# A change to a kernel

A Trainium2 kernel in Tile. Each change is traced through the code before it is run; then its result is given, and at the end why.

## The inputs

The reference program's inputs, by name, type and shape:

~~~text
L0_attn_x: float32 [1, 2048, 256]
L0_attn_W_qkv: float32 [256, 768]
L0_attn_W_o: float32 [256, 256]
L0_ffn_w_gate_up: float32 [2048, 256]
L0_ffn_w_proj: float32 [256, 1024]
L1_attn_Wq: float32 [256, 256]
L1_attn_bq: float32 [256]
L1_attn_Wk: float32 [256, 256]
L1_attn_bk: float32 [256]
L1_attn_Wv: float32 [256, 256]
L1_attn_bv: float32 [256]
L1_attn_Wo: float32 [256, 256]
L1_attn_bo: float32 [256]
L1_ffn_w_gate: float32 [256, 1024]
L1_ffn_w_up: float32 [256, 1024]
L1_ffn_w_down: float32 [1024, 256]
~~~

## The kernel

This version passes the check below. Parts that the changes do not touch are left out, as marked.

~~~python
from collections import deque
from contextlib import ExitStack
import ml_dtypes
import numpy as np
import concourse.bass as bass
import concourse.tile as tile
from concourse import mybir
from concourse._compat import with_exitstack
from concourse.masks import make_identity
F32 = mybir.dt.float32
BF16 = mybir.dt.bfloat16
AF = mybir.ActivationFunctionType
ALU = mybir.AluOpType
AX = mybir.AxisListType
PSUM = bass.MemoryType.PSUM
P = 128
S = 2048
E = 256
DC = E // P
H = 16
D = E // H
SLOT = 32
G = 4
F = 1024
FC = F // P
CH = 512
NCH = S // CH
T = CH // P
ORDER = (1, 2, 3, 0)
HALF = 64
MASK = -1.0e30
RB = D
RM = D + 1
@with_exitstack
def macaron_kernel(ctx: ExitStack, tc: tile.TileContext, a, out):
    nc = tc.nc
    cpool = ctx.enter_context(tc.tile_pool(name="const", bufs=1))
    wpool = ctx.enter_context(tc.tile_pool(name="weights", bufs=1))
    xpool = ctx.enter_context(tc.tile_pool(name="x", bufs=1))
    ps2 = ctx.enter_context(tc.tile_pool(name="ps2", bufs=2, space=PSUM))
    ps3 = ctx.enter_context(tc.tile_pool(name="ps3", bufs=3, space=PSUM))
    ps1 = ctx.enter_context(tc.tile_pool(name="ps1", bufs=1, space=PSUM))
    def ps_pair(name):
        return ps2.tile([P, 2, CH], F32, tag="pair", name=name)
    def ps_one(name):
        return ps3.tile([P, CH], F32, tag="one", name=name)
    def ps_acc(name):
        return ps1.tile([P, CH], F32, tag="acc", name=name)
# ... lines 49 to 58 left out
    xs = [xpool.tile([P, DC, CH], F32, tag=f"x{c}", name=f"x{c}") for c in range(NCH)]
    xns = [xpool.tile([P, DC, CH], F32, tag=f"xn{c}", name=f"xn{c}") for c in range(NCH)]
    def load_x(c, engine):
        engine.dma_start(
            out=xs[c], in_=a["xT"][:, c * CH : (c + 1) * CH].rearrange("(dc p) s -> p dc s", p=P)
        )
    ident = cpool.tile([P, P], F32, name="ident")
    make_identity(nc, ident)
    mask_w = cpool.tile([P, CH], BF16, name="mask_w")
# ... lines 68 to 72 left out
    half_m = cpool.tile([P, P], BF16, name="half_m")
# ... lines 74 to 76 left out
    mean_m = cpool.tile([P, P], F32, name="mean_m")
    nc.vector.memset(mean_m, 1.0 / E)
    ones_m = cpool.tile([P, P], F32, name="ones_m")
    nc.vector.memset(ones_m, 1.0)
    eps_ln = cpool.tile([P, 1], F32, name="eps_ln")
    nc.vector.memset(eps_ln, 1e-5)
    eps_rms = cpool.tile([P, 1], F32, name="eps_rms")
    nc.vector.memset(eps_rms, 4 * float(np.finfo(np.float32).eps))
    lpool = ctx.enter_context(tc.tile_pool(name="ln", bufs=1))
    ffn0_scope = ExitStack()
    w0pool = ffn0_scope.enter_context(tc.tile_pool(name="weights0", bufs=1, side="right"))
    wgu0 = w0pool.tile([P, DC, 2 * F], BF16, name="wgu0")
    wp0 = w0pool.tile([P, FC, E], BF16, name="wp0")
    slope4 = w0pool.tile([P, H], F32, name="slope4")
    base4 = w0pool.tile([P, NCH, H], F32, name="base4")
    alibi = w0pool.tile([P, H, T * NCH], F32, name="alibi")
    jcol = w0pool.tile([P, S // P], F32, name="jcol")
    block_of = w0pool.tile([P, P], BF16, name="block_of")
    later_block = w0pool.tile([P, P], BF16, name="later_block")
    raw_scope = ExitStack()
    rp = raw_scope.enter_context(tc.tile_pool(name="quant_raw", bufs=6))
    qp = raw_scope.enter_context(tc.tile_pool(name="quant", bufs=3))
    def quantize(i):
        if i < 4 * DC:
            n, dc = (0, 2, 1, 3)[i // DC], i % DC
            raw = rp.tile([P, 512], F32, tag="raw", name=f"raw{i}")
# ... lines 103 to 106 left out
        else:
            n = i - 4 * DC
            raw = rp.tile([P, 2, E], F32, tag="raw", name=f"raw{i}")
# ... lines 110 to 115 left out
        aw = qp.tile([P, 512], BF16, tag="aw", bufs=4, name=f"aw{i}")
        nc.scalar.activation(aw, raw, AF.Abs)
        sg = qp.tile([P, 512], BF16, tag="sg", bufs=4, name=f"sg{i}")
# ... lines 119 to 123 left out
        sc = qp.tile([P, 512], BF16, tag="sc", name=f"sc{i}")
        nc.vector.tensor_scalar(sc, ps, 1.0 / 64.0, 1e-8, ALU.mult, ALU.max)
        big = qp.tile([P, 512], BF16, tag="big", name=f"big{i}")
        nc.vector.scalar_tensor_tensor(big, sc, 257.0 / 512.0, aw, ALU.mult, ALU.is_lt)
        df = qp.tile([P, 512], BF16, tag="df", name=f"df{i}")
        nc.vector.tensor_tensor(df, sc, aw, ALU.subtract)
        q = qp.tile([P, 512], BF16, tag="q", name=f"q{i}")
        nc.vector.tensor_tensor(q, big, sg, ALU.mult)
        wh = qp.tile([P, 512], BF16, tag="wh", name=f"wh{i}")
# ... lines 133 to 135 left out
    def load_attn(layer):
        wqkv = wpool.tile([P, DC, 3 * E], F32, tag="wqkv", name=f"wqkv{layer}")
        nc.sync.dma_start(out=wqkv, in_=a[f"w_qkv{layer}"].rearrange("(dc p) f -> p dc f", p=P))
        wo = wpool.tile([P, G // 2, E], F32, tag="wo", name=f"wo{layer}")
        nc.sync.dma_start(out=wo, in_=a[f"w_o{layer}"].rearrange("(q p) d -> p q d", p=P))
        return wqkv, wo
    background = deque()
    held = deque()
    pending = [0] * NCH
    def draw(work):
        while work and next(work[0], "end") == "end":
            work.popleft()
    def pull():
        for work in list(background)[:2]:
            if next(work, "end") == "end":
                background.remove(work)
    def ready(c):
        while pending[c]:
            pull()
    def root(ps, eps, scale, name):
        tt = lpool.tile([P, CH // SLOT, SLOT], F32, tag="tt", name=f"tt_{name}")
        nc.vector.transpose(tt.rearrange("p b s -> p (b s)"), ps)
        r = lpool.tile([P, CH // SLOT], F32, tag="r", bufs=3, name=f"r_{name}")
        nc.scalar.activation(r, tt[:, :, 0], AF.Sqrt, bias=eps, scale=scale)
        return r
    def spread(r, pool, bufs, name):
        nc.vector.reciprocal(r, r)
        sd = pool.tile([P, CH], F32, tag="sd", bufs=bufs, name=f"sd_{name}")
        nc.vector.transpose(
            sd.rearrange("p (b s) -> p b s", s=SLOT),
            r.unsqueeze(2).to_broadcast([P, CH // SLOT, SLOT]),
        )
        return sd
    def high(t):
        t = t.bitcast(BF16)
        return t.rearrange(
            "p a (n two) -> p a n two" if len(t.shape) == 3 else "p (n two) -> p n two", two=2
        )[..., 1]
    def low(t):
        t = t.bitcast(BF16)
        return t.rearrange(
            "p a (n two) -> p a n two" if len(t.shape) == 3 else "p (n two) -> p n two", two=2
        )[..., 0]
    def split(c, hp, name):
        xn = xns[c]
        mid = hp.tile([P, DC, CH], F32, tag="xmid", bufs=2, name=f"xm_{name}")
        nc.vector.tensor_tensor(mid, xn, high(xn), ALU.subtract)
        nc.vector.tensor_tensor(low(xn), mid, high(mid), ALU.subtract)
        return high(xn), high(mid), low(xn)
    def layernorm(c, name):
        pending[c] += 1
        def pieces():
            x, xn = xs[c], xns[c]
            s = lpool.tile([P, CH], F32, tag="s", bufs=2, name=f"s_{name}")
            nc.gpsimd.tensor_tensor(s, x[:, 0, :], x[:, 1, :], ALU.add)
            yield
            yield
            pm = ps_one(f"pm_{name}")
            nc.tensor.matmul(pm, lhsT=mean_m, rhs=s, start=True, stop=True)
            xc = lpool.tile([P, DC, CH], F32, tag="xc", bufs=2, name=f"xc_{name}")
            nc.vector.tensor_tensor(
                xc, x, pm.unsqueeze(1).to_broadcast([P, DC, CH]), ALU.subtract
            )
            nc.scalar.activation(xn, xc, AF.Square)
            v = lpool.tile([P, CH], F32, tag="s", bufs=2, name=f"v_{name}")
            nc.gpsimd.tensor_tensor(v, xn[:, 0, :], xn[:, 1, :], ALU.add)
            yield
            yield
            pv = ps_one(f"pv_{name}")
            nc.tensor.matmul(pv, lhsT=mean_m, rhs=v, start=True, stop=True)
            r = root(pv, eps_ln, 1.0, f"ln_{name}")
            yield
            sd = spread(r, lpool, 2, f"ln_{name}")
            for dc in range(DC):
                nc.gpsimd.tensor_tensor(xn[:, dc, :], xc[:, dc, :], sd, ALU.mult)
            pending[c] -= 1
            yield
        return pieces()
    def gate_up(xn, wgu, f, name):
        pg = ps_pair(f"pg_{name}")
        for half in range(2):
            for dc in range(DC):
                nc.tensor.matmul(
                    pg[:, half, :],
                    lhsT=wgu[:, dc, half * F + f * P : half * F + (f + 1) * P],
                    rhs=xn[:, dc, :],
                    start=dc == 0,
                    stop=dc == DC - 1,
                )
        return pg
    def down(po, h, w, dc, fs):
        for f in fs:
            nc.tensor.matmul(
                po,
                lhsT=w[:, f, dc * P : (dc + 1) * P],
                rhs=h[:, f, :],
                start=f == 0,
                stop=f == FC - 1,
            )
# ... lines 235 to 247 left out
    def member(pg, to, hp, name):
        sl = hp.tile([P, CH], F32, tag="sl", bufs=2, name=f"sl_{name}")
        nc.scalar.activation(sl, pg[:, 0, :], AF.Silu)
        nc.vector.tensor_tensor(to, sl, pg[:, 1, :], ALU.mult)
    def steps0(c, xp, h, hp, name):
        ss = hp.tile([P, CH], F32, tag="ss", bufs=2, name=f"ss_{name}")
        mids = [hp.tile([P, 4, CH], F32, tag="hr", bufs=4, name=f"hm_{name}_{q}") for q in range(2)]
        def last_part(f):
            m = mids[f // 4][:, f % 4, :]
            nc.vector.tensor_tensor(low(h[:, f, :]), m, high(m), ALU.subtract)
        for f in range(FC):
# ... lines 259 to 263 left out
            else:
                sq = hp.tile([P, CH], F32, tag="sq", bufs=2, name=f"sq_{name}_{f}")
# ... lines 266 to 274 left out
    def tail0(c, ss, parts, hp, name):
# ... lines 276 to 281 left out
        for dc in range(DC):
# ... lines 283 to 292 left out
            y = hp.tile([P, CH], F32, tag="y", bufs=1, name=f"y_{name}_{dc}")
# ... lines 294 to 296 left out
    def steps1(c, h, hp, name, sparse):
        for q in range(FC // 4):
            hr = hp.tile([P, 4, CH], F32, tag="hr", bufs=4, name=f"hr_{name}_{q}")
            for r in range(4):
                f = 4 * q + r
                member(gate_up(xns[c], w1[0], f, f"{name}_{f}"), hr[:, r, :], hp, f"{name}_{f}")
                if r == 3:
                    sparse.append(sparsify(h[:, 4 * q : 4 * q + 4, :], hr, hp, f"{name}_{q}"))
                yield
    def sparsify(h, hr, hp, name):
        ab = h
        nc.scalar.activation(ab, hr, AF.Abs)
        ge = hp.tile([P, 6, CH], BF16, tag="ge", bufs=1, name=f"ge_{name}")
        at = 0
# ... lines 311 to 321 left out
        ct = hp.tile([P, 4, CH], BF16, tag="ct", bufs=2, name=f"ct_{name}")
# ... lines 323 to 337 left out
    def tail1(c, h, name, at_end):
        pos = [ps_acc(f"po_{name}_0"), ps_one(f"po_{name}_1")]
        for fs in (range(FC // 2), range(FC // 2, FC)) if at_end else (range(FC),):
            for dc in range(DC):
                down(pos[dc], h, w1[1], dc, fs)
                if fs[-1] == FC - 1:
                    nc.vector.scalar_tensor_tensor(
                        xs[c][:, dc, :], pos[dc], 0.5, xs[c][:, dc, :], ALU.mult, ALU.add
                    )
                yield
    def feed_forwards(stages):
        with tc.tile_pool(name=f"ffn_{stages[0][1]}", bufs=1) as hp:
            tail = None
            sparse = deque()
            xp = None
            for s, (kind, stage, order) in enumerate(stages):
                for at, c in enumerate(order):
                    ready(c)
                    name = f"{stage}_{c}"
                    h = hp.tile([P, FC, CH], F32, tag="h", bufs=2, name=f"h_{name}")
                    if kind == 0:
                        work = steps0(c, xp or split(c, hp, name), h, hp, name)
                        xp = None
                    else:
                        work = steps1(c, h, hp, name, sparse)
                    for f in range(FC):
                        next(work)
                        quantize_on()
                        pull()
                        if tail and f in tail[0]:
                            next(tail[1])
                            if f == tail[0][-1]:
                                tail[2]()
                                tail = None
                        draw(sparse)
                        quantize_on()
                        if kind == 0 and f >= FC - 2 and not xp and at + 1 < NCH:
                            b = order[at + 1]
                            if not pending[b]:
                                xp = split(b, hp, f"{stage}_{b}")
                    def done(c=c, s=s):
                        if s == len(stages) - 1:
                            ending(c, stages[s][1])
                        else:
                            background.append(layernorm(c, f"{stages[s + 1][1]}_{c}"))
                    if kind == 0:
                        try:
                            next(work)
                        except StopIteration as end:
                            tail = ((0, 1, 2, 3), tail0(c, *end.value, hp, name), done)
                    else:
                        last = s == len(stages) - 1 and c == order[-1]
                        tail = ((4, 5), tail1(c, h, name, last), done)
            for k, _ in enumerate(tail[1]):
                while k == 1 and sparse:
                    draw(sparse)
            tail[2]()
    def attention(layer, following):
        wqkv, wo = attn_w[layer]
        VW = D + 1
        with ExitStack() as st:
            kv = st.enter_context(tc.tile_pool(name=f"kv{layer}", bufs=1))
            ap = st.enter_context(tc.tile_pool(name=f"at{layer}", bufs=2))
            kT = [
                kv.tile([P, G, CH], F32, tag=f"kT{c}", name=f"kT{layer}_{c}") for c in range(NCH)
            ]
            va = [
                kv.tile([P, T, H * VW + SLOT - VW], F32, tag=f"va{c}", name=f"va{layer}_{c}")
                for c in range(NCH)
            ]
            qtok = [kv.tile([P, H, SLOT], F32, tag=f"qt{i}", name=f"qt{layer}_{i}") for i in range(2)]
            ktok = [kv.tile([P, H, SLOT], F32, tag=f"kt{i}", name=f"kt{layer}_{i}") for i in range(2)]
            more_q = [
                kv.tile([P, T, 4, SLOT], F32, tag=f"mq{i}", name=f"mq{layer}_{i}") for i in range(2)
            ]
            for i in range(2):
                nc.gpsimd.memset(ktok[i], 0.0)
                nc.gpsimd.memset(ktok[i][:, :, RM : RM + 1], 1.0)
            nc.gpsimd.memset(va[0], 1.0)
            for i in range(2):
                nc.gpsimd.memset(qtok[i], 0.0)
                if layer == 0:
                    nc.gpsimd.tensor_copy(qtok[i][:, :, RB], slope4)
            nc.gpsimd.memset(va[1], 1.0)
            for i in range(2):
                nc.gpsimd.memset(more_q[i], 0.0)
            nc.gpsimd.memset(va[2], 1.0)
            nc.gpsimd.memset(va[3], 1.0)
            acc = ps_acc(f"pav{layer}")
            qTs = {}
            qMs = {}
            zts = {}
            zs = {}
            def project(c, t, lo, hi):
                pp = ps_one(f"pp{layer}_{c}_{t}_{lo}")[:, 0 : hi - lo]
                for dc in range(DC):
                    nc.tensor.matmul(
                        pp,
                        lhsT=xns[c][:, dc, t * P : (t + 1) * P],
                        rhs=wqkv[:, dc, lo:hi],
                        start=dc == 0,
                        stop=dc == DC - 1,
                    )
                return pp
            def rotate(pp, lo, tt, to, name):
                raw = ap.tile([P, H, D], F32, tag="rr", bufs=2, name=f"rr{name}")
                nc.vector.tensor_tensor(
                    raw,
                    pp.rearrange("p (h d) -> p h d", d=D),
                    b_qkv[:, lo : lo + E].rearrange("p (h d) -> p h d", d=D),
                    ALU.add,
                )
                turned = ap.tile([P, H, D], F32, tag="rs", bufs=1, name=f"rs{name}")
                for o in range(2):
                    nc.gpsimd.tensor_tensor(
                        turned[:, :, o::2],
                        raw[:, :, 1 - o :: 2],
                        sin_t[:, tt, o::2].unsqueeze(1).to_broadcast([P, H, D // 2]),
                        ALU.mult,
                    )
                nc.vector.tensor_tensor(
                    raw, raw, cos_t[:, tt, :].unsqueeze(1).to_broadcast([P, H, D]), ALU.mult
                )
                nc.gpsimd.tensor_tensor(to, raw, turned, ALU.add)
            def turn(tok, to, name):
                pt = ps_one(f"pt{name}").rearrange("p (g s) -> p g s", g=G)
                for g in range(G):
                    nc.tensor.transpose(
                        pt[:, g, :],
                        tok[:, 4 * g : 4 * g + 4, :].rearrange("p h s -> p (h s)"),
                        ident,
                    )
                nc.scalar.copy(to, pt)
            def prep_kv(c):
                ready(c)
                for t in range(T):
                    tt = c * T + t
                    kt = ktok[tt % 2]
                    pp = project(c, t, E, 3 * E)
                    vs = va[c][:, t, 0 : H * VW].rearrange("p (h d) -> p h d", d=VW)[:, :, 0:D]
                    pv = pp[:, E : 2 * E].rearrange("p (h d) -> p h d", d=D)
                    if layer == 0:
                        nc.gpsimd.tensor_copy(
                            kt[:, :, RB], jcol[:, tt : tt + 1].to_broadcast([P, H])
                        )
                        nc.scalar.copy(
                            kt[:, :, 0:D], pp[:, 0:E].rearrange("p (h d) -> p h d", d=D)
                        )
                        nc.scalar.copy(vs, pv)
                    else:
                        rotate(pp[:, 0:E], E, tt, kt[:, :, 0:D], f"k{tt}")
                        nc.vector.tensor_tensor(
                            vs,
                            pv,
                            b_qkv[:, 2 * E :].rearrange("p (h d) -> p h d", d=D),
                            ALU.add,
                        )
                    yield
                    if t > 0:
                        turn(ktok[(tt - 1) % 2], kT[c][:, :, (t - 1) * P : t * P], f"k{layer}_{tt - 1}")
                        yield
                turn(kt, kT[c][:, :, (T - 1) * P :], f"k{layer}_{tt}")
                done.add(("kv", c))
                yield
            def prep_q(c):
                ready(c)
                qT = ap.tile([P, G, CH], F32, tag="qT", bufs=2, name=f"qT{layer}_{c}")
                qTs[c] = qT
                for t in range(T):
                    tt = c * T + t
                    qt = qtok[tt % 2]
                    pp = project(c, t, 0, E)
                    if layer == 0:
                        nc.scalar.copy(qt[:, :, 0:D], pp.rearrange("p (h d) -> p h d", d=D))
                    else:
                        rotate(pp, 0, tt, qt[:, :, 0:D], f"q{tt}")
                    yield
                    if t > 0:
                        turn(qtok[(tt - 1) % 2], qT[:, :, (t - 1) * P : t * P], f"q{layer}_{tt - 1}")
                        yield
                turn(qt, qT[:, :, (T - 1) * P :], f"q{layer}_{tt}")
                done.add(("q", c))
                yield
            mxs = {}
            def mx_unit(n, t, kc, slots):
                c, g = divmod(n, G)
                if n not in mxs:
                    mxs[n] = ap.tile([P, T, 4, NCH], F32, tag="mx", name=f"mx{layer}_{n}")
                mx = mxs[n]
                w = (t + 1) * P if kc == c else CH
                for hh in slots:
                    r0 = hh * SLOT
                    pq = ps_one(f"pq{layer}_{n}_{t}_{kc}_{hh}")[:, 0:w]
                    for m in range(0, P, HALF):
                        nc.tensor.matmul(
                            pq[m : m + HALF, :],
                            lhsT=qTs[c][r0 : r0 + SLOT, g, t * P + m : t * P + m + HALF],
                            rhs=kT[kc][r0 : r0 + SLOT, g, 0:w],
                            start=True,
                            stop=True,
                        )
                    to = mx[:, t, hh, kc : kc + 1]
                    if kc < c:
                        nc.vector.tensor_reduce(to, pq, AX.X, ALU.max)
                    else:
                        junk = ap.tile(
                            [P, CH], BF16, tag="junk", bufs=1, name=f"jk{layer}_{n}_{t}_{hh}"
                        )
                        nc.vector.tensor_tensor_reduce(
                            out=junk[:, 0:w],
                            in0=pq,
                            in1=mask_w[:, CH - w : CH],
                            scale=1.0,
                            scalar=MASK,
                            op0=ALU.add,
                            op1=ALU.max,
                            accum_out=to,
                        )
            def mx_end(n, k):
                c, g = divmod(n, G)
                hs = slice(4 * g, 4 * g + 4)
                mq = more_q[k % 2]
                neg = ap.tile([P, T, 4], F32, tag="neg", name=f"neg{layer}_{n}")
                nc.vector.tensor_reduce(
                    neg, mxs.pop(n)[:, :, :, 0 : c + 1], AX.X, ALU.max, negate=True
                )
                if layer == 0:
                    nc.gpsimd.tensor_tensor(
                        mq[:, :, :, RM],
                        neg,
                        base4[:, c, hs].unsqueeze(1).to_broadcast([P, T, 4]),
                        ALU.add,
                    )
                    nc.gpsimd.tensor_scalar(
                        mq[:, :, :, RB],
                        slope4[:, hs].unsqueeze(1).to_broadcast([P, T, 4]),
                        -1.0,
                        None,
                        ALU.mult,
                    )
                else:
                    nc.gpsimd.tensor_copy(mq[:, :, :, RM], neg)
            def mx_turn(n, k):
                c, g = divmod(n, G)
                pt = ps_one(f"ptm{layer}_{n}")
                for t in range(T):
                    nc.tensor.transpose(
                        pt[:, t * P : (t + 1) * P],
                        more_q[k % 2][:, t, :, :].rearrange("p h s -> p (h s)"),
                        ident,
                    )
                qM = ap.tile([P, CH], F32, tag="qM", bufs=2, name=f"qM{layer}_{n}")
                nc.vector.tensor_tensor(qM, pt, qTs[c][:, g, :], ALU.add)
                qMs[n] = qM
            def st_pair(n, kb, hp):
                c, g = divmod(n, G)
                kc, t = divmod(kb, T)
                lo = t * P if kc == c else 0
                ps = ps_pair(f"pst{layer}_{n}_{kb}_{hp}")
                for i in range(2):
                    r0 = (2 * hp + i) * SLOT
                    for m in range(0, P, HALF):
                        nc.tensor.matmul(
                            ps[m : m + HALF, i, lo:CH],
                            lhsT=kT[kc][r0 : r0 + SLOT, g, t * P + m : t * P + m + HALF],
                            rhs=qMs[n][r0 : r0 + SLOT, lo:CH],
                            start=True,
                            stop=not (layer == 0 and kc == c),
                        )
                return ps
            def exp_pair(n, kb, hp, ps):
                c, g = divmod(n, G)
                kc, t = divmod(kb, T)
                lo = t * P if kc == c else 0
                if layer == 0 and kc == c:
                    for i in range(2):
                        r0 = (2 * hp + i) * SLOT
                        for m in range(0, P, HALF):
                            nc.tensor.matmul(
                                ps[m : m + HALF, i, lo : lo + P],
                                lhsT=block_of[r0 : r0 + SLOT, m : m + HALF],
                                rhs=later_block[r0 : r0 + SLOT, :],
                                start=False,
                                stop=True,
                            )
                pT = ap.tile([P, 2, CH], F32, tag="pT", bufs=5, name=f"pT{layer}_{n}_{kb}_{hp}")
                if layer == 0:
                    off = kb - c * T + (NCH - 1) * T
                    for i in range(2):
                        h = 4 * g + 2 * hp + i
                        nc.scalar.activation(
                            pT[:, i, lo:CH],
                            ps[:, i, lo:CH],
                            AF.Exp,
                            bias=alibi[:, h, off : off + 1],
                            scale=0.25,
                        )
                else:
                    nc.scalar.activation(pT[:, :, lo:CH], ps[:, :, lo:CH], AF.Exp, scale=0.25)
                if kc == c:
                    nc.gpsimd.affine_select(
                        out=pT[:, :, lo : lo + P],
                        in_=pT[:, :, lo : lo + P],
                        compare_op=ALU.is_ge,
                        fill=0.0,
                        base=0,
                        pattern=[[0, 2], [1, P]],
                        channel_multiplier=-1,
                    )
                return pT
            def av_part(n, kb, pTs, part):
                c, g = divmod(n, G)
                kc, t = divmod(kb, T)
                lo = t * P if kc == c else 0
                mid = (lo + CH) // 2 if CH - lo > CH // 2 else CH
                a, b = ((lo, mid), (mid, CH))[part]
                if a < b:
                    for hh in range(4):
                        v0 = (4 * g + hh) * VW
                        nc.tensor.matmul(
                            acc[hh * SLOT : (hh + 1) * SLOT, a:b],
                            lhsT=va[kc][:, t, v0 : v0 + SLOT],
                            rhs=pTs[hh // 2][:, hh % 2, a:b],
                            start=kb == 0 and part == 0,
                            stop=kb == (c + 1) * T - 1,
                            skip_group_check=True,
                        )
                if part == 0 and kc == c:
                    divide(n, t)
            def divide(n, t):
                c, g = divmod(n, G)
                q, r = divmod(g, 2)
                if (c, q) not in zts:
                    zts[c, q] = ap.tile(
                        [P, CH // SLOT, SLOT], F32, tag="zt", name=f"zt{layer}_{c}_{q}"
                    )
                yt = ap.tile([P, P // SLOT, SLOT], F32, tag="yt", bufs=3, name=f"yt{layer}_{n}_{t}")
# ... lines 675 to 677 left out
                rd = ap.tile([P, P // SLOT], F32, tag="rd", bufs=3, name=f"rd{layer}_{n}_{t}")
# ... lines 679 to 685 left out
            def turn_back(c, q):
                if q == 0:
                    zs[c] = ap.tile([P, G // 2, CH], F32, tag="z", bufs=1, name=f"z{layer}_{c}")
                nc.vector.transpose(zs[c][:, q, :], zts.pop((c, q)).rearrange("p b s -> p (b s)"))
# ... lines 690 to 715 left out
            LEAD = 3
            maxima = {}
            def put(slot, k, t, kc):
                maxima.setdefault(max(slot, -1), []).append((groups[k], k, t, kc))
            c0 = ORDER[0]
# ... lines 721 to 735 left out
            now = [0]
            def at(steps, fn, *args):
                later.append((now[0] + steps, fn, args))
            def run_due(all_of=False):
                while True:
                    due = [x for x in later if all_of or x[0] <= now[0]]
                    if not due:
                        return
                    later.remove(due[0])
                    due[0][1](*due[0][2])
            done = set()
            preps = deque()
            def step():
                draw(preps)
            def need(*what):
                while what not in done:
                    assert preps, what
                    step()
            left = {}
            for units in maxima.values():
                for u in units:
                    left[u[0]] = left.get(u[0], 0) + 1
            def mx_next(unit, heads):
                n, k, t, kc = unit
                need("q", n // G)
                need("kv", kc)
                mx_unit(n, t, kc, heads)
                if 3 in heads:
                    left[n] -= 1
                    if not left[n]:
                        mx_end(n, k)
                        at(1, mx_turn, n, k)
            preps.extend((prep_kv(0), prep_q(c0)))
            need("q", c0)
            preps.extend(prep_kv(c) for c in range(1, c0 + 1))
            for unit in maxima[-1]:
# ... lines 772 to 777 left out
            last = None
            def turned(n):
                if n % 2 == 1:
                    c, q = divmod(n // 2, G // 2)
                    at(2, turn_back, c, q)
                    if q == G // 2 - 1:
                        for dc in range(DC):
                            at(3 + dc, output, c, dc)
            for i, (n, kb) in enumerate(slots):
                c = n // G
                if kb == 0 and n % G == 0:
                    j = ORDER.index(c) + 1
                    if j < NCH:
                        if ORDER[j] > c:
                            preps.append(prep_kv(ORDER[j]))
                        preps.append(prep_q(ORDER[j]))
                if n not in qMs:
                    run_due(all_of=True)
                units = maxima.get(i, [])
                pTs = [None, None]
                ps = st_pair(n, kb, 1)
                if units:
                    mx_next(units[0], (0, 1))
                pTs[1] = exp_pair(n, kb, 1, ps)
                if last:
                    av_part(*last, 0)
# ... lines 804 to 806 left out
                pTs[0] = exp_pair(n, kb, 0, ps)
                if last:
                    av_part(*last, 1)
                    if last[0] != n:
# ... lines 811 to 826 left out
    def ending(c, stage):
        if stage == "f3":
            nc.sync.dma_start(
                out=out[:, c * CH : (c + 1) * CH].rearrange("(dc p) s -> p dc s", p=P), in_=xs[c]
            )
        else:
            background.append(layernorm(c, f"after_{stage}_{c}"))
    def quantizer():
        tiles = [quantize(i) for i in range(6 * DC)]
        for i in range(3):
            next(tiles[i])
        for i, q in enumerate(tiles):
            next(q)
            if i + 3 < len(tiles):
                next(tiles[i + 3])
            yield
            next(q)
            yield
    quants = quantizer()
    def quantize_on():
        next(quants, None)
    load_x(0, nc.scalar)
    begin = layernorm(0, "f0_0")
    for k in range(6):
        next(begin)
        if k in (0, 2, 4, 5):
            next(quants)
            next(quants)
    for c in range(1, NCH):
        load_x(c, nc.scalar)
        background.append(layernorm(c, f"f0_{c}"))
    for t, k in (
        (slope4, "slope4"), (base4, "base4"), (alibi, "alibi"), (jcol, "jcol"),
        (block_of, "block_of"), (later_block, "later_block"),
    ):
        nc.gpsimd.dma_start(out=t, in_=a[k])
    attn_w = {0: load_attn(0)}
    w1 = None
    feed_forwards([(0, "f0", range(NCH))])
    raw_scope.close()
    attention(0, "f1")
    attn_w[1] = load_attn(1)
    w1pool = ctx.enter_context(tc.tile_pool(name="weights1", bufs=1))
    wgu1 = w1pool.tile([P, DC, 2 * F], F32, name="wgu1")
    nc.sync.dma_start(out=wgu1, in_=a["w_gu1"].rearrange("(dc p) f -> p dc f", p=P))
    wd1 = w1pool.tile([P, FC, E], F32, name="wd1")
    nc.sync.dma_start(out=wd1, in_=a["w_d1"].rearrange("(fc p) d -> p fc d", p=P))
    w1 = (wgu1, wd1)
    cos_t = w1pool.tile([P, S // P, D], F32, name="cos_t")
    sin_t = w1pool.tile([P, S // P, D], F32, name="sin_t")
    b_qkv = w1pool.tile([P, 3 * E], F32, name="b_qkv")
    b_o = w1pool.tile([P, DC], F32, name="b_o")
    for t, k in ((cos_t, "cos"), (sin_t, "sin"), (b_qkv, "b_qkv1"), (b_o, "b_o1")):
        nc.sync.dma_start(out=t, in_=a[k])
    feed_forwards([(0, "f1", ORDER), (1, "f2", (1, 2, 0, 3))])
    ffn0_scope.close()
    attention(1, "f3")
    feed_forwards([(1, "f3", ORDER)])
def _constants():
    f32 = np.float32
    slopes = (2.0 ** (-8.0 / np.arange(1, H + 1))).astype(f32)
# ... lines 888 to 892 left out
    angles = np.arange(S, dtype=f32)[:, None] * theta[None, :]
    sign = np.tile(np.array([-1.0, 1.0], f32), D // 2)
    b = np.arange(P)[:, None] % SLOT
    block = np.arange(P)[None, :] // SLOT
    block_of = (b == block).astype(ml_dtypes.bfloat16)
    later_block = np.where((b > block) & (b < P // SLOT), f32(MASK), f32(0))
    def by_tile(v):
        return np.ascontiguousarray(v.reshape(S // P, P, D).transpose(1, 0, 2))
    return {
        "block_of": block_of,
        "later_block": later_block.astype(ml_dtypes.bfloat16),
        "slope4": np.tile(4 * slopes, (P, 1)),
        "base4": np.tile((4 * slopes)[None, :] * base[:, None], (P, 1, 1)),
        "alibi": np.ascontiguousarray(slopes[None, :, None] * rel),
        "jcol": np.ascontiguousarray(np.arange(S, dtype=f32).reshape(S // P, P).T),
        "cos": by_tile(np.cos(angles)),
        "sin": by_tile(np.sin(angles) * sign),
    }
def _pairs(w):
    return w.reshape(G // 2, 2, 4, D, -1).transpose(0, 2, 1, 3, 4).reshape(H * D, -1)
def kernel(**inputs):
    import concourse.bacc as _bacc
# ... lines 915 to 918 left out
    def grouped(w):
        return w.reshape(FC // 4, P, 4, -1).transpose(0, 2, 1, 3).reshape(F, -1)
    arrays = {
# ... lines 922 to 929 left out
        "w_d1": grouped(v["L1_ffn_w_down"]),
        "w_qkv1": np.concatenate(
            [v["L1_attn_Wq"].T, v["L1_attn_Wk"].T, v["L1_attn_Wv"].T], axis=1
        ),
        "b_qkv1": np.tile(
            np.concatenate([v["L1_attn_bq"], v["L1_attn_bk"], v["L1_attn_bv"]]), (P, 1)
        ),
        "w_o1": _pairs(v["L1_attn_Wo"].T),
        "b_o1": v["L1_attn_bo"].reshape(DC, P).T,
    }
    arrays.update(_constants())
    arrays = {f"in_{k}": np.ascontiguousarray(x) for k, x in arrays.items()}
    nc = _bacc.Bacc("TRN2", target_bir_lowering=False, num_devices=1)
    args = {
        k[3:]: nc.dram_tensor(k, x.shape, _mybir.dt.from_np(x.dtype), kind="ExternalInput").ap()
        for k, x in arrays.items()
    }
    out = nc.dram_tensor("out_dram", (E, S), F32, kind="ExternalOutput").ap()
# ... lines 948 to 952 left out
~~~

## The check

Each version is built for the chip and then run in the instruction-level simulator with its race detector on. The run must end, and the outputs must be finite and agree with the reference within bounds. A version can fail by a data race, a semaphore race, a deadlock, NaN or inf, wrong values, a read of memory that it has not written, or a refusal by the build. The simulator fills memory that was never written with NaN and refuses most reads of bytes that still belong to an earlier tile. Tile gives a tile its slot at its first write; tiles of one tag take their slots in the order in which the code first writes them, while other ready work may be reordered; a deadlock over slots is found when the kernel is built. The race detector takes semaphore waits and drains, with what follows from them, as order. Queue order serves between TensorE's matmuls and transposes, except in the row-tile case below; on another engine it does not order a compute instruction's write after an earlier compute instruction's read, whatever the distance. It also counts as data races, when nothing orders them, two engines on one PSUM bank and 32-partition quadrant, reads included; two matmuls from different row tiles of one tiling mode into one bank and quadrant; and two Pool instructions in which different Q7 cores both read or both write the same 16 partitions, the cores being counted from each operand's start partition. A wait on an engine's compute instruction covers its earlier compute instructions. Most reads of SBUF or PSUM bytes last written under another tensor's name are refused, padding included.

## Change 1, to the kernel above

~~~diff
--- before.py
+++ after.py
@@ -90,7 +90,6 @@
     slope4 = w0pool.tile([P, H], F32, name="slope4")
     base4 = w0pool.tile([P, NCH, H], F32, name="base4")
     alibi = w0pool.tile([P, H, T * NCH], F32, name="alibi")
-    jcol = w0pool.tile([P, S // P], F32, name="jcol")
     block_of = w0pool.tile([P, P], BF16, name="block_of")
     later_block = w0pool.tile([P, P], BF16, name="later_block")
     raw_scope = ExitStack()
@@ -405,119 +404,109 @@
                 kv.tile([P, T, H * VW + SLOT - VW], F32, tag=f"va{c}", name=f"va{layer}_{c}")
                 for c in range(NCH)
             ]
-            qtok = [kv.tile([P, H, SLOT], F32, tag=f"qt{i}", name=f"qt{layer}_{i}") for i in range(2)]
-            ktok = [kv.tile([P, H, SLOT], F32, tag=f"kt{i}", name=f"kt{layer}_{i}") for i in range(2)]
+            qTs = [kv.tile([P, G, CH], F32, tag=f"qT{i}", name=f"qT{layer}_{i}") for i in range(2)]
             more_q = [
                 kv.tile([P, T, 4, SLOT], F32, tag=f"mq{i}", name=f"mq{layer}_{i}") for i in range(2)
             ]
-            for i in range(2):
-                nc.gpsimd.memset(ktok[i], 0.0)
-                nc.gpsimd.memset(ktok[i][:, :, RM : RM + 1], 1.0)
-            nc.gpsimd.memset(va[0], 1.0)
-            for i in range(2):
-                nc.gpsimd.memset(qtok[i], 0.0)
-                if layer == 0:
-                    nc.gpsimd.tensor_copy(qtok[i][:, :, RB], slope4)
-            nc.gpsimd.memset(va[1], 1.0)
-            for i in range(2):
-                nc.gpsimd.memset(more_q[i], 0.0)
+            for i in range(NCH):
+                (nc.vector if i < 2 else nc.gpsimd).memset(kT[i], 0.0)
+                if i < 2:
+                    (nc.gpsimd if i else nc.vector).memset(qTs[i], 0.0)
+                for s in range(4):
+                    nc.sync.dma_start(
+                        out=kT[i][s * SLOT + RB : s * SLOT + RM + 1, :, :],
+                        in_=a["k_rows"][:, i * CH : (i + 1) * CH]
+                        .unsqueeze(1)
+                        .to_broadcast([2, G, CH]),
+                    )
+                    if layer == 0 and i < 2:
+                        nc.sync.dma_start(
+                            out=qTs[i][s * SLOT + RB : s * SLOT + RB + 1, :, :],
+                            in_=a["q_rows"][s : s + 1, :, :],
+                        )
+                if i < 2:
+                    nc.gpsimd.memset(va[i], 1.0)
+                    nc.gpsimd.memset(more_q[i], 0.0)
             nc.gpsimd.memset(va[2], 1.0)
             nc.gpsimd.memset(va[3], 1.0)
             acc = ps_acc(f"pav{layer}")
-            qTs = {}
             qMs = {}
+            def q_of(c):
+                return qTs[ORDER.index(c) % 2]
             zts = {}
             zs = {}
-            def project(c, t, lo, hi):
-                pp = ps_one(f"pp{layer}_{c}_{t}_{lo}")[:, 0 : hi - lo]
-                for dc in range(DC):
-                    nc.tensor.matmul(
-                        pp,
-                        lhsT=xns[c][:, dc, t * P : (t + 1) * P],
-                        rhs=wqkv[:, dc, lo:hi],
-                        start=dc == 0,
-                        stop=dc == DC - 1,
-                    )
-                return pp
-            def rotate(pp, lo, tt, to, name):
-                raw = ap.tile([P, H, D], F32, tag="rr", bufs=2, name=f"rr{name}")
-                nc.vector.tensor_tensor(
-                    raw,
-                    pp.rearrange("p (h d) -> p h d", d=D),
-                    b_qkv[:, lo : lo + E].rearrange("p (h d) -> p h d", d=D),
-                    ALU.add,
-                )
-                turned = ap.tile([P, H, D], F32, tag="rs", bufs=1, name=f"rs{name}")
-                for o in range(2):
-                    nc.gpsimd.tensor_tensor(
-                        turned[:, :, o::2],
-                        raw[:, :, 1 - o :: 2],
-                        sin_t[:, tt, o::2].unsqueeze(1).to_broadcast([P, H, D // 2]),
-                        ALU.mult,
-                    )
-                nc.vector.tensor_tensor(
-                    raw, raw, cos_t[:, tt, :].unsqueeze(1).to_broadcast([P, H, D]), ALU.mult
-                )
-                nc.gpsimd.tensor_tensor(to, raw, turned, ALU.add)
-            def turn(tok, to, name):
-                pt = ps_one(f"pt{name}").rearrange("p (g s) -> p g s", g=G)
-                for g in range(G):
-                    nc.tensor.transpose(
-                        pt[:, g, :],
-                        tok[:, 4 * g : 4 * g + 4, :].rearrange("p h s -> p (h s)"),
-                        ident,
-                    )
-                nc.scalar.copy(to, pt)
-            def prep_kv(c):
+            def prep_qk(c, what, to):
                 ready(c)
-                for t in range(T):
-                    tt = c * T + t
-                    kt = ktok[tt % 2]
-                    pp = project(c, t, E, 3 * E)
-                    vs = va[c][:, t, 0 : H * VW].rearrange("p (h d) -> p h d", d=VW)[:, :, 0:D]
-                    pv = pp[:, E : 2 * E].rearrange("p (h d) -> p h d", d=D)
+                at = 0 if what == "q" else DC
+                dn = ap.tile([P, DC, CH], F32, tag="dn", bufs=2, name=f"dn{layer}_{what}{c}")
+                for i in range(DC):
+                    pp = ps_one(f"pp{layer}_{what}{c}_{i}")
+                    for dc in range(DC):
+                        nc.tensor.matmul(
+                            pp,
+                            lhsT=wqkv[:, dc, (at + i) * P : (at + i + 1) * P],
+                            rhs=xns[c][:, dc, :],
+                            start=dc == 0,
+                            stop=dc == DC - 1,
+                        )
                     if layer == 0:
-                        nc.gpsimd.tensor_copy(
-                            kt[:, :, RB], jcol[:, tt : tt + 1].to_broadcast([P, H])
+                        nc.scalar.copy(dn[:, i, :], pp)
+                    else:
+                        nc.scalar.activation(
+                            dn[:, i, :], pp, AF.Identity, bias=b_qk[:, at + i : at + i + 1]
                         )
-                        nc.scalar.copy(
-                            kt[:, :, 0:D], pp[:, 0:E].rearrange("p (h d) -> p h d", d=D)
+                    if i == 0:
+                        yield
+                if layer == 1:
+                    sw = ap.tile([P, DC, CH], F32, tag="sw", bufs=1, name=f"sw_{what}{c}")
+                    for o in range(2):
+                        nc.sync.dma_start(out=sw[o::2, :, :], in_=dn[1 - o :: 2, :, :])
+                    if c not in turns:
+                        turns[c] = ap.tile([P, 2, CH], F32, tag="cs", bufs=1, name=f"cs_{what}{c}")
+                        nc.sync.dma_start(
+                            out=turns[c], in_=a["cos_sin"][:, :, c * CH : (c + 1) * CH]
                         )
-                        nc.scalar.copy(vs, pv)
-                    else:
-                        rotate(pp[:, 0:E], E, tt, kt[:, :, 0:D], f"k{tt}")
-                        nc.vector.tensor_tensor(
-                            vs,
-                            pv,
-                            b_qkv[:, 2 * E :].rearrange("p (h d) -> p h d", d=D),
-                            ALU.add,
-                        )
+                    cs = turns[c]
                     yield
-                    if t > 0:
-                        turn(ktok[(tt - 1) % 2], kT[c][:, :, (t - 1) * P : t * P], f"k{layer}_{tt - 1}")
-                        yield
-                turn(kt, kT[c][:, :, (T - 1) * P :], f"k{layer}_{tt}")
-                done.add(("kv", c))
+                    nc.vector.tensor_tensor(
+                        dn, dn, cs[:, 0:1, :].to_broadcast([P, DC, CH]), ALU.mult
+                    )
+                    for i in range(DC):
+                        nc.gpsimd.tensor_tensor(sw[:, i, :], sw[:, i, :], cs[:, 1, :], ALU.mult)
+                    yield
+                    nc.vector.tensor_tensor(dn, dn, sw, ALU.add)
+                for u in range(P // D):
+                    b, s = divmod(u, 4)
+                    nc.sync.dma_start(
+                        out=to[s * SLOT : s * SLOT + D, b::2, :], in_=dn[u * D : (u + 1) * D, :, :]
+                    )
+                done.add((what, c))
                 yield
-            def prep_q(c):
+            def prep_v(c):
                 ready(c)
-                qT = ap.tile([P, G, CH], F32, tag="qT", bufs=2, name=f"qT{layer}_{c}")
-                qTs[c] = qT
-                for t in range(T):
-                    tt = c * T + t
-                    qt = qtok[tt % 2]
-                    pp = project(c, t, 0, E)
-                    if layer == 0:
-                        nc.scalar.copy(qt[:, :, 0:D], pp.rearrange("p (h d) -> p h d", d=D))
-                    else:
-                        rotate(pp, 0, tt, qt[:, :, 0:D], f"q{tt}")
+                for t in range(0, T, 2):
+                    pp = ps_one(f"pv{layer}_{c}_{t}").rearrange("p (t f) -> p t f", t=2)
+                    for i in range(2):
+                        for dc in range(DC):
+                            nc.tensor.matmul(
+                                pp[:, i, :],
+                                lhsT=xns[c][:, dc, (t + i) * P : (t + i + 1) * P],
+                                rhs=wqkv[:, dc, 2 * E : 3 * E],
+                                start=dc == 0,
+                                stop=dc == DC - 1,
+                            )
+                    for i in range(2):
+                        vs = va[c][:, t + i, 0 : H * VW].rearrange("p (h d) -> p h d", d=VW)[:, :, 0:D]
+                        pv = pp[:, i, :].rearrange("p (h d) -> p h d", d=D)
+                        if layer == 0:
+                            nc.scalar.copy(vs, pv)
+                        else:
+                            nc.vector.tensor_tensor(
+                                vs, pv, b_v.rearrange("p (h d) -> p h d", d=D), ALU.add
+                            )
+                    if t + 2 == T:
+                        done.add(("v", c))
                     yield
-                    if t > 0:
-                        turn(qtok[(tt - 1) % 2], qT[:, :, (t - 1) * P : t * P], f"q{layer}_{tt - 1}")
-                        yield
-                turn(qt, qT[:, :, (T - 1) * P :], f"q{layer}_{tt}")
-                done.add(("q", c))
-                yield
             mxs = {}
             def mx_unit(n, t, kc, slots):
                 c, g = divmod(n, G)
@@ -531,7 +520,7 @@
                     for m in range(0, P, HALF):
                         nc.tensor.matmul(
                             pq[m : m + HALF, :],
-                            lhsT=qTs[c][r0 : r0 + SLOT, g, t * P + m : t * P + m + HALF],
+                            lhsT=q_of(c)[r0 : r0 + SLOT, g, t * P + m : t * P + m + HALF],
                             rhs=kT[kc][r0 : r0 + SLOT, g, 0:w],
                             start=True,
                             stop=True,
@@ -587,7 +576,7 @@
                         ident,
                     )
                 qM = ap.tile([P, CH], F32, tag="qM", bufs=2, name=f"qM{layer}_{n}")
-                nc.vector.tensor_tensor(qM, pt, qTs[c][:, g, :], ALU.add)
+                nc.vector.tensor_tensor(qM, pt, q_of(c)[:, g, :], ALU.add)
                 qMs[n] = qM
             def st_pair(n, kb, hp):
                 c, g = divmod(n, G)
@@ -744,6 +733,7 @@
                     later.remove(due[0])
                     due[0][1](*due[0][2])
             done = set()
+            turns = {}
             preps = deque()
             def step():
                 draw(preps)
@@ -758,16 +748,21 @@
             def mx_next(unit, heads):
                 n, k, t, kc = unit
                 need("q", n // G)
-                need("kv", kc)
+                need("k", kc)
                 mx_unit(n, t, kc, heads)
                 if 3 in heads:
                     left[n] -= 1
                     if not left[n]:
                         mx_end(n, k)
                         at(1, mx_turn, n, k)
-            preps.extend((prep_kv(0), prep_q(c0)))
+            def prep_k(c):
+                return prep_qk(c, "k", kT[c])
+            def prep_q(c):
+                return prep_qk(c, "q", q_of(c))
+            preps.extend((prep_k(0), prep_q(c0)))
             need("q", c0)
-            preps.extend(prep_kv(c) for c in range(1, c0 + 1))
+            preps.extend(prep_k(c) for c in range(1, c0 + 1))
+            preps.extend(prep_v(c) for c in range(c0 + 1))
             for unit in maxima[-1]:
                 step()
                 step()
@@ -789,8 +784,10 @@
                     j = ORDER.index(c) + 1
                     if j < NCH:
                         if ORDER[j] > c:
-                            preps.append(prep_kv(ORDER[j]))
+                            preps.append(prep_k(ORDER[j]))
                         preps.append(prep_q(ORDER[j]))
+                        if ORDER[j] > c:
+                            preps.append(prep_v(ORDER[j]))
                 if n not in qMs:
                     run_due(all_of=True)
                 units = maxima.get(i, [])
@@ -800,6 +797,7 @@
                     mx_next(units[0], (0, 1))
                 pTs[1] = exp_pair(n, kb, 1, ps)
                 if last:
+                    need("v", last[1] // T)
                     av_part(*last, 0)
                 ps = st_pair(n, kb, 0)
                 if units:
@@ -856,7 +854,7 @@
         load_x(c, nc.scalar)
         background.append(layernorm(c, f"f0_{c}"))
     for t, k in (
-        (slope4, "slope4"), (base4, "base4"), (alibi, "alibi"), (jcol, "jcol"),
+        (slope4, "slope4"), (base4, "base4"), (alibi, "alibi"),
         (block_of, "block_of"), (later_block, "later_block"),
     ):
         nc.gpsimd.dma_start(out=t, in_=a[k])
@@ -872,11 +870,10 @@
     wd1 = w1pool.tile([P, FC, E], F32, name="wd1")
     nc.sync.dma_start(out=wd1, in_=a["w_d1"].rearrange("(fc p) d -> p fc d", p=P))
     w1 = (wgu1, wd1)
-    cos_t = w1pool.tile([P, S // P, D], F32, name="cos_t")
-    sin_t = w1pool.tile([P, S // P, D], F32, name="sin_t")
-    b_qkv = w1pool.tile([P, 3 * E], F32, name="b_qkv")
+    b_qk = w1pool.tile([P, 2 * DC], F32, name="b_qk")
+    b_v = w1pool.tile([P, E], F32, name="b_v")
     b_o = w1pool.tile([P, DC], F32, name="b_o")
-    for t, k in ((cos_t, "cos"), (sin_t, "sin"), (b_qkv, "b_qkv1"), (b_o, "b_o1")):
+    for t, k in ((b_qk, "b_qk1"), (b_v, "b_v1"), (b_o, "b_o1")):
         nc.sync.dma_start(out=t, in_=a[k])
     feed_forwards([(0, "f1", ORDER), (1, "f2", (1, 2, 0, 3))])
     ffn0_scope.close()
@@ -896,17 +893,15 @@
     block = np.arange(P)[None, :] // SLOT
     block_of = (b == block).astype(ml_dtypes.bfloat16)
     later_block = np.where((b > block) & (b < P // SLOT), f32(MASK), f32(0))
-    def by_tile(v):
-        return np.ascontiguousarray(v.reshape(S // P, P, D).transpose(1, 0, 2))
     return {
         "block_of": block_of,
         "later_block": later_block.astype(ml_dtypes.bfloat16),
         "slope4": np.tile(4 * slopes, (P, 1)),
         "base4": np.tile((4 * slopes)[None, :] * base[:, None], (P, 1, 1)),
         "alibi": np.ascontiguousarray(slopes[None, :, None] * rel),
-        "jcol": np.ascontiguousarray(np.arange(S, dtype=f32).reshape(S // P, P).T),
-        "cos": by_tile(np.cos(angles)),
-        "sin": by_tile(np.sin(angles) * sign),
+        "k_rows": np.stack([np.arange(S), np.ones(S)]).astype(f32),
+        "q_rows": np.tile(4 * slopes.reshape(G, 4).T[:, :, None], (1, 1, CH)),
+        "cos_sin": np.tile(np.stack([np.cos(angles).T, (np.sin(angles) * sign).T], 1), (P // D, 1, 1)),
     }
 def _pairs(w):
     return w.reshape(G // 2, 2, 4, D, -1).transpose(0, 2, 1, 3, 4).reshape(H * D, -1)
@@ -931,9 +926,8 @@
         "w_qkv1": np.concatenate(
             [v["L1_attn_Wq"].T, v["L1_attn_Wk"].T, v["L1_attn_Wv"].T], axis=1
         ),
-        "b_qkv1": np.tile(
-            np.concatenate([v["L1_attn_bq"], v["L1_attn_bk"], v["L1_attn_bv"]]), (P, 1)
-        ),
+        "b_qk1": np.concatenate([v["L1_attn_bq"], v["L1_attn_bk"]]).reshape(2 * DC, P).T,
+        "b_v1": np.tile(v["L1_attn_bv"], (P, 1)),
         "w_o1": _pairs(v["L1_attn_Wo"].T),
         "b_o1": v["L1_attn_bo"].reshape(DC, P).T,
     }
~~~

### Trace

1. Hunks in order.
   - `jcol` tile, its load and its array go.
   - `qtok`, `ktok` and the per-chunk `qT` become two `qTs` tiles in the `kv` pool. `kT` is zeroed, and rows RB and RM (16, 17) come by DMA from `k_rows` and `q_rows`.
   - `project`, `rotate`, `turn`, `prep_kv` and the old `prep_q` go. `prep_qk` uses tags `dn` (2 bufs), `sw` (1) and `cs` (1), and `prep_v` writes `va`.
   - `mx_unit` and `mx_turn` read `q_of(c)`.
   - `turns = {}` is added. `need("k")` and `need("v")` replace `need("kv")`, and the queue of preps is reordered.
   - `cos_t`, `sin_t` and `b_qkv` become `b_qk`, `b_v` and a streamed `cos_sin`. The host arrays follow.

2. Head layout. `lhsT=wqkv[:, dc, (at + i) * P : ...]` gives a [128, 512] result, so partition u*16+d of block i is head 8i+u. With `b, s = divmod(u, 4)`, the head is 4(2i+b)+s, so its group is 2i+b. The DMA writes `to[s * SLOT : s * SLOT + D, b::2, :]`, groups b and b+2, from `dn[u * D : (u + 1) * D, :, :]`. For u=0 this is rows 0–15, groups 0 and 2; for u=5, rows 32–47, groups 1 and 3; for u=7, rows 96–111, groups 1 and 3. Shapes are [16, 2, 512] on both sides. Heads land where the old transpose put them.

3. Extra rows. `k_rows` is [2, 2048], j then ones, broadcast over G into rows s*32+16 and s*32+17. That equals the old `jcol` and 1.0. `q_rows` is [4, G, CH], with slopes reshaped (G, 4) and transposed, so entry [s, g] is head 4g+s. In layer 1, row RB of K now holds j instead of 0, but row RB of Q and of `more_q` is zero there, so the product stays 0. Rows 18–31 are zero from the memset, which precedes the DMAs in code, so a tracked write-after-write orders them. Nothing unwritten is read.

4. PSUM in `prep_v`. The pair shares one bank: 2 × 256 fp32 is 2 KiB. Group i=0 runs start and stop before i=1 starts. The Trainium skill's PSUM page says a `first_mm` clears bits over the bank and not data; since group 0 adds nothing afterwards, its sums survive. Closed.

5. Rotation arithmetic. `sw[o::2] = dn[1 - o :: 2]` swaps even and odd partitions, with dim 0 alone stepping partitions, so the DMA pitfall of stepping whole partitions in a later dim is not met. `cos_sin` is [16, 2, 2048] tiled eight times to [128, 2, 2048], and the sign is folded into the sine. Bias `b_qk1` reshaped (4, 128).T gives column `at + i` for the same block. Values agree with the old rotation.

6. Space. In layer 1, `kv` and `at` lose 8 + 16 + 3 KiB (token tiles, old `qT`, `rr` and `rs`) and gain 16 + 8 + 4 + 4 KiB (`qTs`, `dn`, `sw`, `cs`), so +5 KiB. `w1pool` loses 5 KiB and gains about 1 KiB. The net is about +1 KiB per partition. The full total is not formed here.

7. `qTs` reuse. ORDER is (1, 2, 3, 0): c=1 and c=3 use slot 0, c=2 and c=0 use slot 1. `prep_q(3)` is queued when c=2 starts, after the code has issued the maxima and turns of c=1. `prep_q(0)` is queued when c=3 starts, after those of c=2. These are fixed tiles, so Tile orders the later writes after the earlier reads. The `v` reads have `need("v", last[1] // T)`; the last call after the loop is in lines not printed.

8. The `cs` tile in layer 1. The lines are `if c not in turns: turns[c] = ap.tile([P, 2, CH], F32, tag="cs", bufs=1, ...)` and `cs = turns[c]`. Question: is every use of one chunk's tile over before the next chunk's tile is first written?
   - Start: `preps.extend((prep_k(0), prep_q(c0)))` with c0=1. `draw` runs the front generator to its end first. k0 creates `turns[0]` and loads it; q1 creates `turns[1]` and loads it.
   - Next, `prep_k(1)` finds `turns[1]`, which is fine.
   - At c=1: k2 creates `turns[2]`, and q2 uses it. At c=2: k3 creates `turns[3]`, and q3 uses it.
   - At c=3: `ORDER[3]` is 0, not greater than 3, so only `prep_q(0)` is queued. Chunk 0 is in `turns`, so no new tile is made: `cs` is the tile first loaded by k0, three tiles of the same tag earlier.
   Chunks 1, 2 and 3 have their two uses adjacent within the tag's order. Chunk 0 does not.

9. What that late read does. A tile's release depends on all its accessors, so `turns[0]` keeps the only `cs` slot until q0's `nc.vector.tensor_tensor(dn, dn, cs[:, 0:1, :]...)` and the two Pool multiplies by `cs[:, 1, :]`. The load of `turns[1]` waits for that slot. Could q0's work be moved ahead to free it? q0 reads its own `dn`, and tag `dn` has 2 bufs, first written in code order k0, q1, k1, k2, q2, k3, q3, q0. For q0 to get a `dn` slot, those of q1 and k1 must be released, and both are multiplied by `turns[1]`. The chain is: load of `turns[1]` → release of `turns[0]` → q0's rotation → q0's `dn` → release of q1's `dn` → q1's rotation → load of `turns[1]`. The one-buffer `sw` tag closes the same ring, since q0's `sw` comes after q1's.

10. Does layer 0 meet it? `if layer == 1:` guards the `sw` and `cs` block, so `attention(0, "f1")` has no such ring. `attention(1, "f3")` has it, with no schedule that avoids it. Since the release counts q0's reads, the slot is not handed over early, so a stale read is not what occurs.

11. Weighing. Layout, extra rows, bias, PSUM grouping and `qTs` reuse all close. The one fault found is certain: `turns[0]` is held by a one-slot tag across three later chunks, and the tile that needs its slot is a prerequisite of its last reader. A deadlock over slots is found at build time, before anything is simulated. The forecast is that the build reports a deadlock on the `cs` slot in layer 1.

Verdict before the run: it deadlocks (chance of passing: 3 in 100).

### Result

The version deadlocked.

~~~text
DeadlockException: Deadlock detected!
Tile cs_q1_11236 (needed by I-11237, InstDMACopy from kernel.py::466) is waiting for a slot of tag 'cs' of pool 'at1' (bufs=1); all of that tag's slots are held by cs_k0_11210.
Tile sw_k1_11259 (needed by I-11260, InstDMACopy from kernel.py::463) is waiting for a slot of tag 'sw' of pool 'at1' (bufs=1); all of that tag's slots are held by sw_q1_11233.
If the tiles on a line above must be live at the same time, raise bufs= for their tag or give some of them another tag.
  line 942, in kernel: with _tile.TileContext(nc) as tc:
~~~

## Trying a fix

Steps 8 and 9 found it: cs_q1_11236 waits for the one cs slot held by cs_k0_11210, and sw_k1_11259 waits behind sw_q1_11233, whose chain is blocked in turn. A repair must end chunk 0's early tile and load cos_sin afresh for q0.

~~~diff
--- before.py
+++ after.py
@@ -463,4 +463,5 @@
                         nc.sync.dma_start(out=sw[o::2, :, :], in_=dn[1 - o :: 2, :, :])
                     if c not in turns:
+                        turns.clear()
                         turns[c] = ap.tile([P, 2, CH], F32, tag="cs", bufs=1, name=f"cs_{what}{c}")
                         nc.sync.dma_start(
~~~

With the preps drawn in the order k0, q1, k1, k2, q2, k3, q3, q0, clearing the dictionary gives five tiles: cs_k0, cs_q1, cs_k2, cs_k3 and cs_q0. Each has all its uses before the next one's load, so the ring opens. No space is added and names stay distinct. The risk left is what the deadlock hid: races or wrong values in the new DMA paths, which the trace's layout checks make unlikely. Chance of passing: 85 in 100.

The patched version passed the check.

The run confirms that the ring is gone and that the hidden paths pass the check; it was not run on a chip. The patch cures the fault, for the check, and gives up the reuse of chunk 0's table, so five loads replace four. "A repair must end chunk 0's early tile" is too strong: by the printed order a second `cs` slot would also open the ring, untested, if 4 KiB more per partition fit, which was not counted.

## Why change 1 failed

The rule is that a slot passes on only after the last reader of its tile, and that reader must not itself wait for the tile that needs the slot. It comes from Tile's release, which depends on all accessors. Before the change the rotation tables used no rotating tag: `cos_t` and `sin_t` were resident in `w1pool`, so a late read of them held no rotating slot.

On a chip. The build stops while the instructions are being ordered, so no program exists and nothing reaches a chip.

The trace in hindsight. The forecast was right. Step 8 decided it, by following `ORDER[3]` back to chunk 0, and step 9 closed the ring. Recounted: the first `cs` tile is followed by three more of its tag, and the space change is 32 − 27 KiB in the attention pools and about −4 KiB in `w1pool`.

Step 6 did not form the full space total, and step 7 left the last `v` read to unprinted lines. The patched version changes neither and passes, which closes both for the check. The layout, bias and rotation claims of steps 2, 3 and 5 are likewise left standing by that pass.

To carry over. When a change keeps tiles of a rotating tag for later use, list the uses in issue order. At each new tile's first write, count the earlier tiles of the tag that still have a reader to come: if they fill every slot, check whether each of those tiles has a reader that waits on the new tile, through data, through another tag or through a fixed order on an engine.
